# Normalized-adjacency graph propagation with residual and layer normalization over 8192 rows

A Trainium2 kernel in raw Bass, and a series of changes to it. Each change is traced through the code, then its result is given.

The kernel cuts the 8192 rows into 16 panels of 512 and runs steps `t` from -1 to 15; each step `t` from 0 on multiplies column block `t` of `adj` by `y` into all 16 panels of `acc`, and each step before the last finishes the row sums of panel `t + 1`. The sync engine loads blocks into a six-slot `ring` and into `held`, which keeps near-diagonal blocks for later products. The vector engine reduces blocks into two halves of `block_sum`, GpSimd adds them into `part`, the tensor engine forms products in four PSUM banks and row sums in `row_ps`, and the vector engine gathers each bank into `acc` and builds the next `y` in `scale_x`. An epilogue transposes each panel, scales it on the scalar engine, adds the panel's own term, normalizes it and stores it. Counting semaphores such as `multiplied`, `gathered`, `summed`, `part_added` and the four `lane` entries order everything.

## The reference

~~~python
import numpy as np
import jax
import jax.numpy as jnp
def _softmax(x, axis=-1):
    return jax.nn.softmax(x, axis=axis)
def _gelu(x):
    return jax.nn.gelu(x, approximate=True)
def _silu(x):
    return jax.nn.silu(x)
def _sigmoid(x):
    return jax.nn.sigmoid(x)
def _layernorm(x, axis=-1, eps=1e-05):
    m = jnp.mean(x, axis=axis, keepdims=True)
    v = jnp.var(x, axis=axis, keepdims=True)
    return (x - m) / jnp.sqrt(v + eps)
def _scatter_add(tgt, idx, src, axis=0):
    return tgt.at[idx].add(src)
def _segment_sum(src, seg, n):
    return jax.ops.segment_sum(src, seg, n)
kernel_name = 'mk_adj_resnorm_d1_adj_r2_fc2b85'
def setup_inputs(seed: int=0):
    np.random.seed(seed)
    _w = jnp.asarray
    def _rec_inputs():
        import jax
        import jax.numpy as jnp
        _gk = jax.random.key(seed)
        x = -0.000929 + 1 * jax.random.normal(jax.random.fold_in(_gk, 1), (8192, 128), jnp.float32)
        _a = jax.random.bernoulli(jax.random.fold_in(_gk, 2), 0.000488281, (8192, 8192))
        _a = jnp.logical_or(_a, jnp.eye(8192, dtype=bool))
        _af = _a.astype(jnp.float32)
        _af = _af * jax.random.uniform(jax.random.fold_in(_gk, 3), (8192, 8192), jnp.float32, 0.05, 1)
        adj = _af
        return (x, adj)
    x, adj = _rec_inputs()
    def _L0_gnn_setup():
        import jax, jax.numpy as jnp
        import numpy as np
        N, D = (4096, 128)
        key = jax.random.key(seed)
        k1, k2 = jax.random.split(key)
        h = jax.random.normal(k1, (N, D), dtype=jnp.float32)
        adj = jax.random.uniform(k2, (N, N), dtype=jnp.float32)
        I = jnp.eye(N, dtype=jnp.float32)
        lambda_ = jnp.array(1.0, dtype=jnp.float32)
        return {'h': h, 'adj': adj, 'I': I, 'lambda_': lambda_}
    _L0_gnn_all = _L0_gnn_setup()
    _L0_gnn_in = {k: v for k, v in _L0_gnn_all.items() if k in ('lambda_',)}
    del _L0_gnn_all
    return {'x': x, 'adj': adj, 'L0_gnn_lambda_': _L0_gnn_in['lambda_']}
def reference(x, adj, L0_gnn_lambda_):
    import jax
    import jax.numpy as jnp
    def _L0_gnn_ref(h, adj, I, lambda_):
        import jax, jax.numpy as jnp
        import numpy as np
        N, D = (4096, 128)
        lambda_max = 1.0 + jax.nn.relu(lambda_)
        alpha = (2.0 * lambda_max - 2.0) / lambda_max
        beta = 2.0 / lambda_max
        Ak = alpha * I + beta * adj
        row_sum = Ak.sum(axis=1)
        d_inv_sqrt = jnp.power(row_sum, -0.5)
        d_inv_sqrt = jnp.where(jnp.isinf(d_inv_sqrt), 0.0, d_inv_sqrt)
        A = d_inv_sqrt[:, None] * Ak * d_inv_sqrt[None, :]
        return A @ h
    eye = jnp.eye(8192, dtype=adj.dtype)
    x = _layernorm(x + _L0_gnn_ref(x, adj, eye, L0_gnn_lambda_), axis=-1)
    return x
_drawn_inputs = setup_inputs
def setup_inputs(seed=0):
    import zlib
    import numpy as np
    out = dict(_drawn_inputs(seed))
    spreads = {}
    factors = {}
    for name, (base, spread) in spreads.items():
        noise = np.random.default_rng([zlib.crc32(name.encode()), seed]).standard_normal(out[name].shape)
        drawn = base * np.exp(spread * noise) if base else spread * noise
        out[name] = jnp.asarray(drawn.astype(out[name].dtype))
    for name, factor in factors.items():
        out[name] = (out[name] * factor).astype(out[name].dtype)
    return out
~~~

## The kernel

This version passes the check below.

~~~python
from contextlib import ExitStack
import concourse.bass as bass
from concourse import mybir
ALU = mybir.AluOpType
ACT = mybir.ActivationFunctionType
AX = mybir.AxisListType
F32 = mybir.dt.float32
P = 128
K = 4
W = P * K
D = 128
EPS = 1e-5
BAND = 3
RING = 6
LANES = 4
BANKS = 4
TURN_LAG = 2
MIXED = 4
SUMS = 2
def gnn_resnorm(nc, x, adj, lam, out):
    N = x.shape[0]
    NP = N // W
    LAST = NP - 1
    adj_rows = adj.rearrange("c r p f -> (c r p) f")
    x_rows = x.rearrange("(r p k) d -> (r p) (k d)", p=P, k=K)
    out_rows = out.rearrange("(r p k) d -> (r p) (k d)", p=P, k=K)
    class Step:
        def __init__(self, t, before):
            self.t = t
            self.held = [t] + [r for r in range(t - BAND, t) if r >= 0] if t >= 0 else []
            self.pairs = max(0, LAST - (t + 1 + BAND))
            self.tail = LAST - t - self.pairs
            self.again = max(0, t - BAND)
            self.width = 2 if t >= 0 else 1
            if before is None:
                self.load0 = self.ring0 = self.prod0 = self.sum0 = 0
            else:
                self.load0, self.ring0, self.prod0, self.sum0 = before.ends
            w, cols = self.width, self.width - 1
            self.load_tail = self.load0 + w * self.pairs
            self.ring_tail = self.ring0 + w * self.pairs
            self.load_again = self.load_tail + w * self.tail
            self.ring_again = self.ring_tail + cols * self.tail
            self.prod_pairs = self.prod0 + len(self.held)
            self.prod_tail = self.prod_pairs + cols * self.pairs
            self.prod_again = self.prod_tail + cols * self.tail
            self.sum_tail = self.sum0 + w * self.pairs
            self.sum_end = self.sum_tail + w * self.tail
            self.ends = (self.load_again + self.again, self.ring_again + self.again,
                         self.prod_again + self.again, self.sum_end)
            self.after_row = min(2, self.again) if t < LAST else 0
    steps = []
    for t in range(-1, NP):
        steps.append(Step(t, steps[-1] if steps else None))
    final = steps[-1]
    def repeat(eng, count, unroll, body, first=0, apart=0):
        for s in range(first, first + apart):
            body(s, s, 0)
        first, count = first + apart, count - apart
        full = count // unroll
        if full >= 2:
            with eng.Fori(0, full) as i:
                for j in range(unroll):
                    body(i * unroll + (first + j), first + j, i)
        else:
            full = 0
        for s in range(first + full * unroll, first + count):
            body(s, s, 0)
    with ExitStack() as ctx:
        def sb(name, shape):
            return ctx.enter_context(nc.sbuf_tensor(name, shape, F32))
        def ps(name, shape):
            return ctx.enter_context(nc.psum_tensor(name, shape, F32))
        def sem(name):
            return ctx.enter_context(nc.semaphore(name))
        acc = sb("acc", [P, NP * W])
        part = sb("part", [P, NP * W])
        ring = sb("ring", [P, RING * K * W])
        held = sb("held", [P, (BAND + 1) * (BAND + 2) // 2 * K * W])
        block_sum = sb("block_sum", [P, SUMS * W])
        xin = sb("xin", [P, 2, W])
        y = sb("y", [P, 2, W])
        ones = sb("ones", [P, 1])
        neg_half = sb("neg_half", [P, K])
        ident = sb("ident", [P, P])
        lam_sb = sb("lam_sb", [P, 1])
        coef = sb("coef", [P, 8])
        alpha, beta = coef[:, 4:5], coef[:, 3:4]
        rs = sb("rs", [P, 5, K])
        d_all = sb("d_all", [P, NP * K])
        d_sq = sb("d_sq", [P, NP * K])
        own = sb("own", [P, NP * K])
        nbr = sb("nbr", [P, NP * K])
        stats = sb("stats", [P, 2, K, 6])
        mv = sb("mv", [P, 2, K, 2])
        rstd = sb("rstd", [P, 2, K])
        var_eps = sb("var_eps", [P, 2, K])
        shift = sb("shift", [P, 2, K])
        nmean = sb("nmean", [P, 2, K])
        prod = ps("prod", [P, BANKS * 512])
        row_ps = ps("row_ps", [P, 512])
        turned = ps("turned", [P, 2, 512])
        lane = [sem(f"load_lane{j}") for j in range(LANES)]
        ring_free = sem("ring_free")
        summed = sem("summed")
        part_added = sem("part_added")
        multiplied = sem("multiplied")
        gathered = sem("gathered")
        row_summed = sem("row_summed")
        pow_asked = sem("pow_asked")
        pow_done = sem("pow_done")
        y_ready = sem("y_ready")
        x_loaded = [sem(f"x_loaded{j}") for j in range(2)]
        lam_loaded = sem("lam_loaded")
        pool_set = sem("pool_set")
        ident_set = sem("ident_set")
        dve_chain = sem("dve_chain")
        pool_chain = sem("pool_chain")
        scales_ready = sem("scales_ready")
        xe_loaded = [sem(f"xe_loaded{j}") for j in range(2)]
        transposed = sem("transposed")
        nbr_scaled = sem("nbr_scaled")
        own_scaled = sem("own_scaled")
        stats_done = sem("stats_done")
        norm_ready = sem("norm_ready")
        normed = sem("normed")
        stored = [sem(f"stored{j}") for j in range(2)]
        def slot(q):
            return ring[:, bass.ds((q % RING) * (K * W), K * W)]
        def held_slot(r, c):
            d = c - r
            s = d * (d + 1) // 2 + c % (d + 1)
            return held[:, s * K * W:(s + 1) * K * W]
        def adj_block(c, r):
            return adj_rows[bass.ds((c * NP + r) * P, P), :]
        def bank(m):
            return prod[:, bass.ds((m % BANKS) * 512, 512)]
        def sum_buf(e):
            return block_sum[:, bass.ds((e % SUMS) * W, W)]
        def panel(t, r):
            return t[:, bass.ds(r * W, W)]
        def wait_load(eng, base, per, unroll, i, extra=0):
            value = base // LANES + 1 + extra + i * (per * unroll // LANES)
            if not isinstance(value, int) or value > 0:
                eng.wait_ge(lane[base % LANES], value * 16)
        def pair_unroll(w):
            return LANES // w
        def epilogue_rows():
            return final.held + list(range(final.again))
        def result(e):
            return out_buf[:, (e % 2) * W:(e % 2 + 1) * W]
        out_buf = held[:, 0:2 * W]
        own_x = held[:, 2 * W:4 * W]
        mixed = held[:, 4 * W:(4 + MIXED) * W]
        block = ctx.enter_context(nc.Block())
        @block.sync
        def _(sp):
            sp.dma_start(lam_sb[:, :], lam[0:1, 0:1].to_broadcast([P, 1])).then_inc(lam_loaded, 16)
            def load(dst, src, n, per, unroll, i):
                wait_load(sp, n, per, unroll, i, extra=-1)
                sp.dma_start(dst, src).then_inc(lane[n % LANES], 16)
            def load_ring(q, qbase, src, n, per, unroll, i):
                if qbase >= RING:
                    sp.wait_ge(ring_free, q - (RING - 1))
                load(slot(q), src, n, per, unroll, i)
            for st in steps:
                t, w = st.t, st.width
                u = pair_unroll(w)
                def pair(s, base, i):
                    n, q = st.load0 + w * base, st.ring0 + w * s
                    qb = st.ring0 + w * base
                    load_ring(q, qb, adj_block(LAST - s, t + 1), n, w, u, i)
                    if t >= 0:
                        load_ring(q + 1, qb + 1, adj_block(t, s + (t + 1)), n + 1, w, u, i)
                repeat(sp, st.pairs, u, pair, apart=RING if t < 0 else 0)
                for s in range(st.tail):
                    n, q = st.load_tail + w * s, st.ring_tail + s
                    c = LAST - st.pairs - s
                    if t >= 0 and s == 0:
                        sp.wait_ge(multiplied, st.prod_pairs)
                    load(held_slot(t + 1, c), adj_block(c, t + 1), n, 0, 0, 0)
                    if t >= 0:
                        load_ring(q, q, adj_block(t, t + 1 + st.pairs + s), n + 1, 0, 0, 0)
                def again(s, base, i):
                    load_ring(st.ring_again + s, st.ring_again + base, adj_block(t, s),
                              st.load_again + base, 1, LANES, i)
                repeat(sp, st.again, LANES, again)
        @block.tensor
        def _(pe):
            def product(rhs, m, mbase, t):
                if mbase >= BANKS:
                    pe.wait_ge(gathered, m - (BANKS - 1))
                for k in range(K):
                    mm = pe.matmul(bank(m), y[:, t % 2, k * D:(k + 1) * D], rhs[:, k * W:(k + 1) * W],
                                   start=(k == 0), stop=(k == K - 1))
                mm.then_inc(multiplied, 1)
            def row_sums(r, sums):
                pe.wait_ge(part_added, sums)
                for k in range(K):
                    mm = pe.matmul(row_ps[:, k:k + 1], part[:, r * W + k:(r + 1) * W:K], ones[:, :],
                                   start=True, stop=True)
                mm.then_inc(row_summed, 1)
            def turn(e):
                r = epilogue_rows()[e]
                pe.wait_ge(gathered, final.prod0 + e + 1)
                if e == 0:
                    pe.wait_ge(ident_set, 1)
                if e >= 2:
                    pe.wait_ge(nbr_scaled, e - 1)
                for k in range(K):
                    mm = pe.transpose(turned[:, e % 2, k * P:(k + 1) * P],
                                      acc[:, r * W + k:(r + 1) * W:K], ident[:, :])
                mm.then_inc(transposed, 1)
            pe.wait_ge(pool_set, 1)
            for st in steps:
                t, w = st.t, st.width
                u = pair_unroll(w)
                if t >= 0:
                    pe.wait_ge(y_ready, t + 1)
                    for j, r in enumerate(st.held):
                        product(held_slot(r, t), st.prod0 + j, st.prod0 + j, t)
                    def pair(s, base, i):
                        wait_load(pe, st.load0 + w * base + 1, w, u, i)
                        product(slot(st.ring0 + 1 + w * s), st.prod_pairs + s, st.prod_pairs + base, t)
                    repeat(pe, st.pairs, u, pair, apart=BANKS - 1 if t == 0 else 0)
                    for s in range(st.tail):
                        wait_load(pe, st.load_tail + w * s + 1, 0, 0, 0)
                        product(slot(st.ring_tail + s), st.prod_tail + s, st.prod_tail + s, t)
                if t == LAST:
                    break
                def again(s, base, i):
                    wait_load(pe, st.load_again + base, 1, LANES, i)
                    product(slot(st.ring_again + s), st.prod_again + s, st.prod_again + base, t)
                repeat(pe, st.again - st.after_row, LANES, again)
                row_sums(t + 1, st.sum_end)
                repeat(pe, st.after_row, LANES, again, first=st.again - st.after_row)
            for e in range(NP + TURN_LAG):
                if len(final.held) <= e < NP:
                    s = e - len(final.held)
                    wait_load(pe, final.load_again + s, 0, 0, 0)
                    product(slot(final.ring_again + s), final.prod0 + e, final.prod0 + e, LAST)
                if e >= len(final.held):
                    for f in range(e - TURN_LAG if e > len(final.held) else 0, e - TURN_LAG + 1):
                        turn(f)
        @block.vector
        def _(dve):
            link_count = [0]
            def link(ins):
                link_count[0] += 1
                ins.then_inc(dve_chain, 1)
                dve.wait_ge(dve_chain, link_count[0])
            link(nc.vector.memset(ones[:, :], 1.0))
            dve.wait_ge(lam_loaded, 16)
            link(nc.vector.tensor_scalar(coef[:, 0:1], lam_sb[:, :], 0.0, 1.0, ALU.max, ALU.add))
            link(nc.vector.reciprocal(coef[:, 1:2], coef[:, 0:1]))
            link(nc.vector.tensor_scalar(coef[:, 2:3], coef[:, 0:1], 2.0, -2.0, ALU.mult, ALU.add))
            link(nc.vector.tensor_scalar(beta, coef[:, 1:2], 2.0, None, ALU.mult))
            link(nc.vector.tensor_tensor(alpha, coef[:, 2:3], coef[:, 1:2], ALU.mult))
            dve.wait_ge(pool_set, 1)
            def block_sums(src, e, ebase, done=None):
                if ebase >= SUMS:
                    dve.wait_ge(part_added, e - (SUMS - 1))
                nc.vector.tensor_reduce(sum_buf(e), src.rearrange("p (k i) -> p i k", k=K), AX.X,
                                        ALU.add).then_inc(summed, 1)
            def free_slots(sums, count):
                dve.wait_ge(summed, sums)
                dve.sem_inc(ring_free, count)
            def gather(m, r):
                nc.vector.tensor_tensor(panel(acc, r), panel(acc, r), bank(m), ALU.add).then_inc(gathered, 1)
            def scale_x(r):
                dve.wait_ge(row_summed, r + 1)
                link(nc.vector.tensor_scalar(rs[:, 0, :], row_ps[:, 0:K], beta, alpha, ALU.mult, ALU.add))
                link(nc.vector.tensor_scalar(rs[:, 1, :], rs[:, 0, :], 0.0, None, ALU.is_equal))
                nc.vector.tensor_tensor(rs[:, 2, :], rs[:, 0, :], rs[:, 1, :], ALU.add).then_inc(pow_asked, 1)
                link(nc.vector.tensor_scalar(rs[:, 3, :], rs[:, 1, :], -1.0, 1.0, ALU.mult, ALU.add))
                dve.wait_ge(pow_done, r + 1)
                d = d_all[:, r * K:(r + 1) * K]
                link(nc.vector.tensor_tensor(d, rs[:, 4, :], rs[:, 3, :], ALU.mult))
                dve.wait_ge(x_loaded[r % 2], 16 * (r // 2 + 1))
                nc.vector.tensor_tensor(y[:, r % 2, :].rearrange("p (k d) -> p k d", k=K),
                                        xin[:, r % 2, :].rearrange("p (k d) -> p k d", k=K),
                                        d.unsqueeze(2).to_broadcast([P, K, D]), ALU.mult).then_inc(y_ready, 1)
            for st in steps[:-1]:
                t, w = st.t, st.width
                u = pair_unroll(w)
                for j, r in enumerate(st.held):
                    dve.wait_ge(multiplied, st.prod0 + j + 1)
                    gather(st.prod0 + j, r)
                def pair(s, base, i):
                    n, q, e = st.load0 + w * base, st.ring0 + w * s, st.sum0 + w * s
                    eb = st.sum0 + w * base
                    wait_load(dve, n, w, u, i)
                    block_sums(slot(q), e, eb)
                    if t >= 0:
                        wait_load(dve, n + 1, w, u, i)
                        block_sums(slot(q + 1), e + 1, eb + 1)
                        dve.wait_ge(multiplied, st.prod_pairs + s + 1)
                        free_slots(e + 2, 2)
                        gather(st.prod_pairs + s, s + (t + 1))
                    else:
                        free_slots(e + 1, 1)
                repeat(dve, st.pairs, u, pair, apart=SUMS if t < 0 else 0)
                for s in range(st.tail):
                    n, q, e = st.load_tail + w * s, st.ring_tail + s, st.sum_tail + w * s
                    c = LAST - st.pairs - s
                    wait_load(dve, n, 0, 0, 0)
                    block_sums(held_slot(t + 1, c), e, e)
                    if t >= 0:
                        wait_load(dve, n + 1, 0, 0, 0)
                        block_sums(slot(q), e + 1, e + 1)
                        dve.wait_ge(multiplied, st.prod_tail + s + 1)
                        free_slots(e + 2, 1)
                        gather(st.prod_tail + s, t + 1 + st.pairs + s)
                def again(s, base, i):
                    dve.wait_ge(multiplied, st.prod_again + s + 1)
                    dve.sem_inc(ring_free, 1)
                    gather(st.prod_again + s, s)
                repeat(dve, st.again - st.after_row, LANES, again)
                scale_x(t + 1)
                repeat(dve, st.after_row, LANES, again, first=st.again - st.after_row)
            dve.wait_ge(y_ready, NP)
            nc.vector.tensor_scalar(nbr[:, :], d_all[:, :], beta, None, ALU.mult)
            link(nc.vector.tensor_tensor(d_sq[:, :], d_all[:, :], d_all[:, :], ALU.mult))
            nc.vector.tensor_scalar(own[:, :], d_sq[:, :], alpha, 1.0, ALU.mult, ALU.add).then_inc(scales_ready, 1)
            def panel_stats(e):
                b = e % 2
                dve.wait_ge(nbr_scaled, e + 1)
                dve.wait_ge(own_scaled, e + 1)
                if e >= 2:
                    dve.wait_ge(norm_ready, e - 1)
                m = mixed[:, e % MIXED * W:(e % MIXED + 1) * W]
                link(nc.vector.tensor_tensor(m, m, own_x[:, b * W:(b + 1) * W], ALU.add))
                for k in range(K):
                    ins = nc.vector.bn_stats(stats[:, b, k, :], m[:, k * D:(k + 1) * D])
                link(ins)
                for k in range(K):
                    ins = nc.vector.bn_aggr(mv[:, b, k, :], stats[:, b, k, :])
                ins.then_inc(stats_done, 1)
            lag = TURN_LAG + 1
            for e in range(NP + lag):
                if e < NP:
                    dve.wait_ge(multiplied, final.prod0 + e + 1)
                    if e >= len(final.held):
                        dve.sem_inc(ring_free, 1)
                    gather(final.prod0 + e, epilogue_rows()[e])
                if e >= lag:
                    panel_stats(e - lag)
        @block.gpsimd
        def _(pool):
            link_count = [0]
            def link(ins):
                link_count[0] += 1
                ins.then_inc(pool_chain, 1)
                pool.wait_ge(pool_chain, link_count[0])
            nc.gpsimd.memset(part[:, :], 0.0)
            nc.gpsimd.memset(neg_half[:, :], -0.5)
            link(nc.gpsimd.memset(ident[:, :], 0.0))
            nc.gpsimd.affine_select(out=ident[:, :], in_=ident[:, :], compare_op=ALU.not_equal, fill=1.0,
                                    base=0, pattern=[[-1, P]], channel_multiplier=1).then_inc(ident_set, 1)
            nc.gpsimd.memset(acc[:, :], 0.0).then_inc(pool_set, 1)
            pool.wait_ge(pool_set, 1)
            def add_sums(e, ebase, r):
                pool.wait_ge(summed, e + 1)
                if ebase >= 1:
                    pool.wait_ge(part_added, e)
                nc.gpsimd.tensor_tensor(panel(part, r), panel(part, r), sum_buf(e),
                                        ALU.add).then_inc(part_added, 1)
            for st in steps[:-1]:
                t, w = st.t, st.width
                def pair(s, base, i):
                    e = st.sum0 + w * s
                    add_sums(e, st.sum0 + w * base, t + 1)
                    if t >= 0:
                        add_sums(e + 1, st.sum0 + w * base + 1, s + (t + 1))
                repeat(pool, st.pairs + st.tail, 2, pair, apart=1 if t < 0 else 0)
                pool.wait_ge(pow_asked, t + 2)
                nc.gpsimd.tensor_tensor(rs[:, 4, :], rs[:, 2, :], neg_half[:, :], ALU.pow).then_inc(pow_done, 1)
            def norm_scales(e):
                b = e % 2
                pool.wait_ge(stats_done, e + 1)
                if e >= 2:
                    pool.wait_ge(normed, e - 1)
                nc.gpsimd.tensor_scalar(nmean[:, b, :], mv[:, b, :, 0], -1.0, None, ALU.mult)
                link(nc.gpsimd.tensor_scalar(var_eps[:, b, :], mv[:, b, :, 1], EPS, None, ALU.add))
                link(nc.gpsimd.tensor_tensor(rstd[:, b, :], var_eps[:, b, :], neg_half[:, :], ALU.pow))
                nc.gpsimd.tensor_tensor(shift[:, b, :], nmean[:, b, :], rstd[:, b, :],
                                        ALU.mult).then_inc(norm_ready, 1)
            pool.wait_ge(scales_ready, 1)
            pool.wait_ge(multiplied, final.prod_pairs)
            for e in range(NP + 1):
                if e < NP:
                    r, b = epilogue_rows()[e], e % 2
                    pool.wait_ge(xe_loaded[b], 16 * (e // 2 + 1))
                    if e >= 2:
                        pool.wait_ge(stats_done, e - 1)
                    nc.gpsimd.tensor_tensor(
                        own_x[:, b * W:(b + 1) * W].rearrange("p (k d) -> p k d", k=K),
                        xin[:, b, :].rearrange("p (k d) -> p k d", k=K),
                        own[:, r * K:(r + 1) * K].unsqueeze(2).to_broadcast([P, K, D]),
                        ALU.mult).then_inc(own_scaled, 1)
                if e >= 1:
                    norm_scales(e - 1)
        @block.scalar
        def _(act):
            for r in range(NP):
                if r >= 2:
                    act.wait_ge(y_ready, r - 1)
                act.dma_start(xin[:, r % 2, :], x_rows[r * P:(r + 1) * P, :]).then_inc(x_loaded[r % 2], 16)
            def load_x(e):
                r = epilogue_rows()[e]
                if e >= 2:
                    act.wait_ge(own_scaled, e - 1)
                act.dma_start(xin[:, e % 2, :], x_rows[r * P:(r + 1) * P, :]).then_inc(xe_loaded[e % 2], 16)
            act.wait_ge(scales_ready, 1)
            load_x(0)
            act.wait_ge(multiplied, final.prod_pairs)
            for e in range(NP + 2):
                if e + 1 < NP:
                    load_x(e + 1)
                if e < NP:
                    r, b = epilogue_rows()[e], e % 2
                    act.wait_ge(transposed, e + 1)
                    m0 = e % MIXED * W
                    if e >= MIXED:
                        act.wait_ge(stats_done, e - MIXED + 1)
                    for k in range(K):
                        ins = nc.scalar.activation(mixed[:, m0 + k * D:m0 + (k + 1) * D],
                                                   turned[:, b, k * P:(k + 1) * P], ACT.Copy,
                                                   scale=nbr[:, r * K + k:r * K + k + 1])
                    ins.then_inc(nbr_scaled, 1)
                if e >= 2:
                    f, b = e - 2, e % 2
                    m0 = f % MIXED * W
                    act.wait_ge(norm_ready, f + 1)
                    if f >= 2:
                        act.wait_ge(stored[b], 16 * (f // 2))
                    for k in range(K):
                        ins = nc.scalar.activation(result(f)[:, k * D:(k + 1) * D],
                                                   mixed[:, m0 + k * D:m0 + (k + 1) * D], ACT.Identity,
                                                   bias=shift[:, b, k:k + 1], scale=rstd[:, b, k:k + 1])
                    ins.then_inc(normed, 1)
                    r = epilogue_rows()[f]
                    act.wait_ge(normed, f + 1)
                    act.dma_start(out_rows[r * P:(r + 1) * P, :], result(f)).then_inc(stored[b], 16)
            for j in range(2):
                act.wait_ge(stored[j], 16 * (NP // 2))
def kernel(x, adj, L0_gnn_lambda_):
    import numpy as np
    import concourse.bacc as bacc
    from concourse.bass_utils import run_bass_kernel_spmd
    x, adj, lam = np.asarray(x), np.asarray(adj), np.asarray(L0_gnn_lambda_)
    NP = x.shape[0] // W
    blocks = adj.reshape(NP, W, NP, P, K).transpose(2, 0, 3, 4, 1).reshape(NP, NP, P, K * W)
    arrays = {"x_dram": np.ascontiguousarray(x), "adj_dram": np.ascontiguousarray(blocks),
              "lam_dram": np.ascontiguousarray(lam.reshape(1, 1))}
    nc = bacc.Bacc("TRN2", target_bir_lowering=False, num_devices=1)
    args = [nc.dram_tensor(n, a.shape, mybir.dt.from_np(a.dtype), kind="ExternalInput").ap()
            for n, a in arrays.items()]
    out = nc.dram_tensor("out_dram", x.shape, F32, kind="ExternalOutput").ap()
    gnn_resnorm(nc, *args, out)
    r = run_bass_kernel_spmd(nc, [arrays], core_ids=[0])
    return r.results[0]["out_dram"]
~~~

## The check

Each version is built for the chip and then run in the instruction-level simulator with its race detector on. The run must end, and the outputs must be finite and agree with the reference within bounds. A version can fail by a data race (a PSUM bank conflict among them), a semaphore race, a deadlock, NaN or inf, wrong values, a read of memory that it has not written, or a refusal by the build. The simulator fills memory that was never written with NaN and refuses most reads of bytes that still belong to an earlier tile.

## Change 1, to the kernel above

~~~diff
--- before.py
+++ after.py
@@ -15,6 +15,7 @@
 LANES = 4
 BANKS = 4
 TURN_LAG = 2
+BEFORE_ROW = 2
 MIXED = 4
 SUMS = 2
 def gnn_resnorm(nc, x, adj, lam, out):
@@ -48,7 +49,7 @@
             self.sum_end = self.sum_tail + w * self.tail
             self.ends = (self.load_again + self.again, self.ring_again + self.again,
                          self.prod_again + self.again, self.sum_end)
-            self.after_row = min(2, self.again) if t < LAST else 0
+            self.after_row = self.again - min(BEFORE_ROW, self.again)
     steps = []
     for t in range(-1, NP):
         steps.append(Step(t, steps[-1] if steps else None))
@@ -100,7 +101,8 @@
         prod = ps("prod", [P, BANKS * 512])
         row_ps = ps("row_ps", [P, 512])
         turned = ps("turned", [P, 2, 512])
-        lane = [sem(f"load_lane{j}") for j in range(LANES)]
+        lane = [sem(f"ring_lane{j}") for j in range(LANES)]
+        held_loaded = [sem(f"held_loaded{d}") for d in range(BAND + 1)]
         ring_free = sem("ring_free")
         summed = sem("summed")
         part_added = sem("part_added")
~~~

The change redefines `after_row` so that `row_sums` and `scale_x` come after at most `BEFORE_ROW` of a step's `again` products, renames the `lane` semaphores, and declares `held_loaded`. Two things are to be checked: whether `part_added` at `st.sum_end` covers every sum of row `t + 1` without a wait cycle at the earlier point, and whether the longer second `repeat` keeps its lane counts, slots and panels right.

`sum_end` is `sum0` plus `w * (pairs + tail)`, and `again` calls neither `block_sums` nor `add_sums`. In step `t` the first loads of pairs and tail bring row `t + 1`, columns 15 down to `t + 1`; columns 0 to `t` came as second loads of steps 0 to `t`. All 16 are in `part` at `sum_end`.

Both engines split at `st.again - st.after_row`, now at most 2. The vector engine's gathers before `scale_x` need only products issued before `row_sums`. GpSimd's adds need only its own earlier adds and `block_sums` already issued, from loads that precede the `again` loads. No wait points forward, and the later products read `y[:, t % 2]` while `scale_x` writes the other half, whose last readers, the products of step `t - 1`, the vector engine has already gathered.

At `t = 14`, `again` is 11 and `after_row` 9: two trips of four cover `s` 2 to 9, then `s = 10`. The lane count `(load_again + 2 + j) // 4 + 1 + i` is that of load `load_again + s`; slot, bank and panel also use `s`. At `LAST` the value goes unused. The renamed list keeps four entries, and `held_loaded` is never used.

Verdict: it passes the check.

Result: the version passed the check.

## Change 2, on top of change 1

This one passes the check and is taken as given; a later change starts from it.

~~~diff
--- before.py
+++ after.py
@@ -101,8 +101,7 @@
         prod = ps("prod", [P, BANKS * 512])
         row_ps = ps("row_ps", [P, 512])
         turned = ps("turned", [P, 2, 512])
-        lane = [sem(f"ring_lane{j}") for j in range(LANES)]
-        held_loaded = [sem(f"held_loaded{d}") for d in range(BAND + 1)]
+        lane = [sem(f"load_lane{j}") for j in range(LANES)]
         ring_free = sem("ring_free")
         summed = sem("summed")
         part_added = sem("part_added")
~~~

## Change 3, to the kernel above

~~~diff
--- before.py
+++ after.py
@@ -299,7 +299,7 @@
                         gather(st.prod_pairs + s, s + (t + 1))
                     else:
                         free_slots(e + 1, 1)
-                repeat(dve, st.pairs, u, pair, apart=SUMS if t < 0 else 0)
+                repeat(dve, st.pairs, u, pair)
                 for s in range(st.tail):
                     n, q, e = st.load_tail + w * s, st.ring_tail + s, st.sum_tail + w * s
                     c = LAST - st.pairs - s
@@ -328,7 +328,7 @@
                 dve.wait_ge(own_scaled, e + 1)
                 if e >= 2:
                     dve.wait_ge(norm_ready, e - 1)
-                m = mixed[:, e % MIXED * W:(e % MIXED + 1) * W]
+                m = mixed[:, b * W:(b + 1) * W]
                 link(nc.vector.tensor_tensor(m, m, own_x[:, b * W:(b + 1) * W], ALU.add))
                 for k in range(K):
                     ins = nc.vector.bn_stats(stats[:, b, k, :], m[:, k * D:(k + 1) * D])
~~~

The change drops the `apart=SUMS` argument from the vector engine's `repeat` over `pair`, and makes `panel_stats` index `mixed` by `b` instead of `e % MIXED`. Two things are to be checked: whether `block_sums` waits on `part_added` before every reuse of a `sum_buf` half, and whether `panel_stats(e)` addresses the slot of `mixed` that the scalar engine filled for panel `e`.

At `t = -1`, `pairs` is 12, the unroll is 4 and `sum0` is 0. Without `apart`, `repeat` makes a loop of three trips whose bodies have `base` 0 to 3. `block_sums` emits its wait only `if ebase >= SUMS`, decided once when the body is built. Bodies 0 and 1 have `ebase` 0 and 1, so they carry no `part_added` wait on any trip.

On trip 0, sums 2 and 3 wait for `part_added` 1 and 2. On trip 1, body 0 writes sum 4 into `sum_buf` half 0, last filled by sum 2. Overwriting it needs `part_added >= 3`, but the vector engine has waited only for 2. Its other waits there are a load lane and its own `summed`; neither follows GpSimd. The write to `block_sum` races with GpSimd's read of sum 2.

In the epilogue `b` is `e % 2`, while the scalar engine fills slot `e % MIXED`. At `e = 2`, `panel_stats` takes slot 0 while panel 2 lies in slot 2. That is a second fault, but it comes after steps -1 to 14, whereas the first strikes in step -1.

Verdict: it fails with a data race.

Result: the version failed with a data race.

~~~text
RaceCondition: Single-core race (core 0)
WRITE(block_sum) without proper synchronization with prior op READ(block_sum) which is Pool instruction #13, but this WRITE is only synchronized with Pool instructions through #12.
Prior Instruction I-7226 :  PL TensorTensor wait:S[part_added]>=R[Pool_tmp_7215] out=[dt.float32@part_set:[[8192, 128], [1, 512]]] in=[dt.float32@part_set:[[8192, 128], [1, 512]], dt.float32@block_sum_set:[[1024, 128], [1, 512]]] op=AluOpType.add  update:S[part_added]++1
Current Instruction I-4581 : DVE TensorReduce out=[dt.float32@block_sum_set:[[1024, 128], [1, 512]]] in=[dt.float32@ring_set:R[DVE_tmp_4590][[12288, 128], [1, 512], [512, 4]]] op=AluOpType.add axis=AxisListType.X  update:S[summed]++1
~~~

## Change 4, on top of change 2

~~~diff
--- before.py
+++ after.py
@@ -28,7 +28,7 @@
     class Step:
         def __init__(self, t, before):
             self.t = t
-            self.held = [t] + [r for r in range(t - BAND, t) if r >= 0] if t >= 0 else []
+            self.held = [r for r in range(t - BAND, t + 1) if r >= 0] if t >= 0 else []
             self.pairs = max(0, LAST - (t + 1 + BAND))
             self.tail = LAST - t - self.pairs
             self.again = max(0, t - BAND)
~~~

The change lists a step's `held` rows in ascending order, so row `t` comes last instead of first. Two things are to be checked: whether every engine takes the row of each product from the same order, `epilogue_rows` included, and whether adjacent `gather` calls, across step boundaries too, never update the same panel of `acc` without a wait between them.

The tensor engine issues `product(held_slot(r, t), st.prod0 + j, ...)` and the vector engine `gather(st.prod0 + j, r)`, both from `enumerate(st.held)`, so bank and row stay matched. In the last step the products take 12, 13, 14, 15, and `epilogue_rows()` begins with the same list for gathers, `turn`, loads, scales and stores. Each held block was loaded and summed before `scale_x(r)`, which `y_ready >= t + 1` covers since `r <= t`. Reuse of `held` waits for `multiplied` at `prod_pairs`, a count that does not depend on order.

From `m = 4` on, product `m` waits for `gathered >= m - 3`, and gather `m` waits for `multiplied >= m + 1`. Gather `m` therefore follows the completion of gather `m - 4`.

Every step from 0 on has 16 products, each panel once. Steps 0 to 3 run 0 to 15, so a panel returns after 16. Step 4 runs 1 to 15 then 0, step 5 runs 2 to 15 then 0, 1: most panels return after 15, and the one leaving `held` after 31. The last step continues this rotation. Every distance exceeds 4, so no two updates of one `acc` panel are unordered.

Verdict: it passes the check.

Result: the version passed the check.
